# A change to a kernel

A Trainium2 kernel in raw Bass. Each change is traced through the code before it is run; then its result is given, and at the end why.

## The inputs

From the reference program:

~~~python
kernel_name = 'mk_xattn_ffn_d2_seqx_r8_2cc354'
~~~

The reference program's inputs, by name, type and shape:

~~~text
x: float32 [2, 512, 128]
ctx_1024: float32 [2, 77, 128]
L0_xattn_Wq: float32 [128, 128]
L0_xattn_bq: float32 [128]
L0_xattn_Wk: float32 [128, 128]
L0_xattn_bk: float32 [128]
L0_xattn_Wv: float32 [128, 128]
L0_xattn_bv: float32 [128]
L0_xattn_scale: float32 [1, 1, 128]
L0_ffn_Wr: float32 [8, 128]
L0_ffn_W1: float32 [8, 512, 128]
L0_ffn_W2: float32 [8, 128, 256]
L1_xattn_Wq: float32 [128, 128]
L1_xattn_Wkv: float32 [128, 256]
L1_ffn_W1: float32 [512, 128]
L1_ffn_b1: float32 [512]
L1_ffn_W2: float32 [128, 512]
L1_ffn_b2: float32 [128]
~~~

## The kernel

This version passes the check below. Parts that the changes do not touch are left out, as marked.

~~~python
import concourse.bass as bass
from concourse import mybir
from contextlib import ExitStack
import numpy as np
P = 128
B, N_TOK, C = 2, 512, 128
CTX = 77
HEADS = 16
HEAD_DIM = C // HEADS
EXPERTS, FFN = 8, 256
TILES = N_TOK // P
CHUNKS_PER_EXPERT = FFN // P
CHUNKS = EXPERTS * CHUNKS_PER_EXPERT
FF1 = 4 * C
FF1_CHUNKS = FF1 // P
# ... lines 16 to 19 left out
LN_EPS = 1e-5
# ... lines 21 to 29 left out
def build(nc, x, pack, rows, w1, w2, ternary_w, out):
# ... lines 31 to 33 left out
    with ctx:
        def sb(name, shape, dt=f32):
            return ctx.enter_context(nc.sbuf_tensor(name, shape, dt))
        def sem(name):
            return ctx.enter_context(nc.semaphore(name))
        def bank(name):
            return ctx.enter_context(nc.psum_tensor(name, [P, 512], f32))
        def per_half(name, shape, dt=f32):
            return [sb(f"{name}_{h}", shape, dt) for h in range(B)]
# ... lines 43 to 47 left out
        x_in = per_half("x_in", [P, TILES, C])
        def packed(name):
            a, b = PACK[name]
            return small[:, a:b]
        ctxT, ident = packed("ctxT"), packed("ident")
# ... lines 53 to 73 left out
        bq_inv_sp = sb("bq_inv_sp", [P, 1])
# ... lines 75 to 88 left out
        v1 = sb("v1", [CTX, B, C])
        LN = range(8)
        ln_stats = [sb(f"ln_stats_{i}", [P, TILES, 6]) for i in LN]
# ... lines 92 to 104 stand in the diff
        q_inv_eps = per_half("q_inv_eps", [P, TILES])
        den = per_half("den", [P, TILES, HEADS])
# ... lines 107 to 113 stand in the diff
        top8_at = per_half("top8_at", [P, TILES, 8], u32)
        gap = per_half("gap", [P, TILES])
        gap_tanh = per_half("gap_tanh", [P, TILES])
# ... lines 117 to 121 left out
        routeT = per_half("routeT", [2 * EXPERTS, N_TOK], f32r)
        moeT = [sb("moeT", [P, N_TOK])] * B
        x2 = per_half("x2", [P, TILES, C])
# ... lines 125 to 147 stand in the diff
        acc_ps = bank("acc_ps")
# ... lines 149 to 154 stand in the diff
        w1_in = [sem(f"w1_in_{e}") for e in range(EXPERTS)]
        w2_in = [sem(f"w2_in_{e}") for e in range(EXPERTS)]
        ones_set, powers_set, v_ones_set = sem("ones_set"), sem("powers_set"), sem("v_ones_set")
        scale_row_ps, scale_read = sem("scale_row_ps"), sem("scale_read")
# ... lines 159 to 165 left out
        k1T_ps_ready, k1T_ready = sem("k1T_ps_ready"), sem("k1T_ready")
        wqk_ps_ready, wqk_ready = sem("wqk_ps_ready"), sem("wqk_ready")
        v1_ps_ready, v1_ready = sem("v1_ps_ready"), sem("v1_ready")
# ... lines 169 to 198 stand in the diff
            sem("ff_ps_ready"), sem("gelu_ready"), sem("gelu_hi_ready"), sem("gelu_lo_ready"))
        y_ps_ready, y_ready, y_stored = sem("y_ps_ready"), sem("y_ready"), sem("y_stored")
        dve_chain, act_chain, pool_chain = sem("dve_chain"), sem("act_chain"), sem("pool_chain")
        def ln_index(layer, h, which):
            return 4 * layer + 2 * h + which
        block = ctx.enter_context(nc.Block())
        @block.sync
        def _(sp_q):
# ... lines 207 to 219 stand in the diff
                sp_q.wait_ge(y_ready, h + 1)
                sp_q.dma_start(out[:, h, :], yT[h][:, :]).then_inc(y_stored, 16)
            sp_q.wait_ge(y_stored, 16 * B)
        @block.gpsimd
        def _(pool):
            nc.gpsimd.memset(ones[:, :], 1.0).then_inc(ones_set, 1)
            nc.gpsimd.memset(half_power[:, :], 0.5).then_inc(powers_set, 1)
            nc.gpsimd.memset(neg_half_power[:, :], -0.5).then_inc(powers_set, 1)
# ... lines 228 to 236 stand in the diff
                                        ALU.pow).then_inc(k_factor_ready, 1)
            def q_root(h):
# ... lines 239 to 241 left out
            def w_lo(e):
                pool.wait_ge(w_hi_ready, 2 * e + 2)
                nc.gpsimd.tensor_tensor(w1_lo[:, e, :], w1_raw[:, e % RAW, :], w1_hi[:, e, :].bitcast(f32),
                                        ALU.subtract).then_inc(w_lo_ready, 1)
# ... lines 246 to 282 stand in the diff
                act.wait_ge(w1_in[e], 16)
                nc.scalar.activation(w1_hi[:, e, :], w1_raw[:, e % RAW, :], ACT.Copy).then_inc(w_hi_ready, 1)
                act.wait_ge(w2_in[e], 16)
                nc.scalar.activation(w2_hi[:, e, :, :], w2_raw[:, e % RAW, :, :], ACT.Copy).then_inc(w_hi_ready, 1)
# ... lines 287 to 313 left out
            def abs_sums():
                act.wait_ge(tw_in, 16)
                for i in range(2):
                    if i:
                        act.wait_ge(abs_ready, i)
# ... lines 319 to 330 stand in the diff
                nc.scalar.activation(q_sq[h][:, :], q_act[h][:, :], ACT.Square).then_inc(q_sq_ready, 1)
# ... lines 332 to 352 stand in the diff
                if n >= HL:
                    act.wait_ge(w2_done, n - HL + 1)
                nc.scalar.activation(hid_hi[n % HL][:, :], hid[n % AB][:, :], ACT.Copy).then_inc(hid_hi_ready, 1)
            def read_acc(h):
                act.wait_ge(acc_ready, h + 1)
                nc.scalar.activation(moeT[h][:, :], acc_ps[:, :], ACT.Copy).then_inc(moeT_ready, 1)
            def softmax_exp(h):
                act.wait_ge(s_shift_ready, h + 1)
                nc.scalar.activation(s_exp[h][:, :, :], s_shift[h][:, :, :], ACT.Exp,
                                     scale=float(1.0 / np.sqrt(C))).then_inc(s_exp_ready, 1)
            def read_probsT(h):
                act.wait_ge(probsT_ps_ready, h + 1)
                nc.scalar.activation(probsT[h][:, :], side1[0:CTX, :], ACT.Copy).then_inc(probsT_ready, 1)
            def ff_gelu(h, c):
                k = FF1_CHUNKS * h + c
                act.wait_ge(ff_ps_ready, k + 1)
                if h:
                    act.wait_ge(gelu_lo_ready, k - FF1_CHUNKS + 1)
# ... lines 371 to 451 stand in the diff
            links = [0]
# ... lines 453 to 456 left out
            def ln_begin(src, i):
                for t in range(TILES):
                    last = nc.vector.bn_stats(ln_stats[i][:, t, :], src[:, t, :])
                link(last)
# ... lines 461 to 473 stand in the diff
                                                    op0=ALU.max, op1=ALU.add))
# ... lines 475 to 504 left out
            def select_round():
                nc.vector.tensor_tensor(select[:, :, :],
                                        ident[0:2 * EXPERTS, 0:EXPERTS].unsqueeze(2).broadcast_to([2 * EXPERTS, EXPERTS, P]),
                                        ident[0:2 * EXPERTS, EXPERTS:2 * EXPERTS].unsqueeze(2).broadcast_to([2 * EXPERTS, EXPERTS, P]),
                                        ALU.add).then_inc(select_ready, 1)
            def q_second(h):
                dve.wait_ge(q_relu_ready, h + 1)
                nc.vector.tensor_scalar(q_act[h][:, :], q_relu[h][:, :], eps_inv_sp[:, :], None, ALU.add).then_inc(q_act_ready, 1)
            def q_third(h):
                dve.wait_ge(q_sq_ready, h + 1)
                nc.vector.tensor_tensor(q_cube[h][:, :], q_sq[h][:, :], q_act[h][:, :], ALU.mult).then_inc(q_cube_ready, 1)
            def att0_begin(h):
                dve.wait_ge(att0_ps_ready, h + 1)
                link(nc.vector.reciprocal(q_rec[h][:, :], side0[:, 0:TILES]))
                nc.vector.tensor_tensor(q_ratio[h][:, :], side0[:, TILES:2 * TILES], q_rec[h][:, :],
                                        ALU.mult).then_inc(q_ratio_ready, 1)
            def att0_end(h):
# ... lines 522 to 530 left out
                for i, ps in enumerate((side0[:, P:P + 2 * KV_COLS], side1[:, 0:2 * KV_COLS])):
                    nd = ps.rearrange("p (t c) -> p t c", t=2)[:, :, 0:C]
                    last = nc.vector.tensor_tensor(
# ... lines 534 to 536 left out
                        ALU.mult)
                last.then_inc(att0_read, 1)
                dve.wait_ge(att0_read, h + 1)
# ... lines 540 to 546 stand in the diff
                lg = side1[:, 0:TILES * EXPERTS].rearrange("p (t e) -> p t e", t=TILES)
# ... lines 548 to 554 left out
            def route_weights(h):
# ... lines 556 to 572 left out
                nc.vector.tensor_tensor(route_hl[h][:, :, EXPERTS:2 * EXPERTS], route[h][:, :, :],
                                        route_hl[h][:, :, 0:EXPERTS].bitcast(f32), ALU.subtract).then_inc(route_ready, 1)
            def route_T(h):
                dve.wait_ge(routeT_ps_ready, h + 1)
# ... lines 577 to 588 stand in the diff
                    dve.wait_ge(w2_done, n - HL + 1)
                nc.vector.tensor_tensor(hid_lo[n % HL][:, :], hid[n % AB][:, :], hid_hi[n % HL][:, :].bitcast(f32),
                                        ALU.subtract).then_inc(hid_lo_ready, 1)
# ... lines 592 to 596 left out
            def ternary(i):
# ... lines 598 to 600 left out
                nc.vector.scalar_tensor_tensor(out=tern[:, i, :], in0=tw_raw[:, i, :], scalar=t_hi[:, i:i + 1],
                                               in1=below[:, :], op0=ALU.is_gt, op1=ALU.subtract).then_inc(tern_ready, 1)
            def add_moe(h):
                dve.wait_ge(moe_ps_ready, h + 1)
                nc.vector.tensor_tensor(x2[h][:, :, :], side0[:, :].rearrange("p (t c) -> p t c", t=TILES),
                                        x1[h][:, :, :], ALU.add).then_inc(x2_ready, 1)
                dve.wait_ge(x2_ready, h + 1)
            def softmax_shift(h):
                dve.wait_ge(score_ps_ready, h + 1)
                sc = side0[:, 0:TILES * CTX].rearrange("p (t k) -> p t k", t=TILES)
# ... lines 611 to 628 stand in the diff
                                        ALU.subtract).then_inc(xn4_lo_ready, 1)
            def ff_rest(h, c):
                k = FF1_CHUNKS * h + c
                dve.wait_ge(gelu_hi_ready, k + 1)
                nc.vector.tensor_tensor(gelu_lo[c][:, :], gelu[c][:, :], gelu_hi[c][:, :].bitcast(f32),
# ... lines 634 to 713 stand in the diff
            xn4_rest(1)
            for c in range(FF1_CHUNKS):
                ff_rest(1, c)
# ... lines 717 to 726 stand in the diff
                nc.tensor.matmul(gate_ps[1][:, 0:C], ones[0:1, :], row_sb[:, 4 * C:5 * C],
# ... lines 728 to 746 left out
            def head_sums():
# ... lines 748 to 753 left out
                last.then_inc(kvh_ps_ready, 1)
# ... lines 755 to 766 stand in the diff
                pe.wait_ge(q_sq_ready, h + 1)
# ... lines 768 to 770 left out
                for t in range(TILES):
                    last = nc.tensor.matmul(side0[:, TILES + t:TILES + t + 1], q_six[h][:, t * P:(t + 1) * P], ones[:, 0:1],
# ... lines 773 to 783 stand in the diff
                pe.wait_ge(logits_read, h + 1)
# ... lines 785 to 788 left out
            def spread(g):
# ... lines 790 to 794 left out
                nc.tensor.matmul(spread_ps[:, :], select[:, e, :], routeT[h][:, :], start=True, stop=True).then_inc(spread_ready, 1)
# ... lines 796 to 821 stand in the diff
                e, c = divmod(j, CHUNKS_PER_EXPERT)
# ... lines 823 to 827 left out
                hi, lo = hid_hi[m % HL][:, :], hid_lo[m % HL][:, :]
# ... lines 829 to 831 left out
                if j == CHUNKS - 1:
                    pe.wait_ge(w2_done, m + 1)
# ... lines 834 to 840 stand in the diff
                if h == 0:
                    pe.wait_ge(tern_ready, 1)
                for t in range(TILES):
                    last = nc.tensor.transpose(side0[:, t * P:(t + 1) * P], moeT[h][:, t * P:(t + 1) * P], ident)
                last.then_inc(moe_ps_ready, 1)
            def scores(h):
                pe.wait_ge(xn3T_ready, h + 1)
                pe.wait_ge(x2_ready, h + 1)
                pe.wait_ge(wqk_ready, 1)
                for t in range(TILES):
                    last = nc.tensor.matmul(side0[:, t * CTX:(t + 1) * CTX], xn3T[h][:, t * P:(t + 1) * P],
# ... lines 852 to 860 stand in the diff
                for t in range(TILES):
                    last = nc.tensor.matmul(side0[:, t * C:(t + 1) * C], probsT[h][:, t * P:(t + 1) * P], v1[:, h, :],
# ... lines 863 to 869 stand in the diff
                    pe.wait_ge(y_ready, h)
# ... lines 871 to 873 left out
            def ff_up(h, c):
                pe.wait_ge(xn4_lo_ready, h + 1)
                pe.wait_ge(tern_ready, 2)
# ... lines 877 to 883 stand in the diff
                nc.tensor.matmul(ff_ps[c][:, :], w, xn4_lo[h][:, :], start=True, stop=False)
                nc.tensor.matmul(ff_ps[c][:, :], w, xn4_hi[h][:, :], start=False, stop=True).then_inc(ff_ps_ready, 1)
            def ff_down(h, c):
# ... lines 887 to 891 left out
                if c == FF1_CHUNKS - 1:
                    last.then_inc(y_ps_ready, 1)
# ... lines 894 to 958 stand in the diff
            for c in range(FF1_CHUNKS):
                ff_up(1, c)
            for c in range(FF1_CHUNKS):
                ff_down(1, c)
# ... lines 963 to 995 left out
~~~

## The check

Each version is built for the chip and then run in the instruction-level simulator with its race detector on. The run must end, and the outputs must be finite and agree with the reference within bounds. A version can fail by a data race, a semaphore race, a deadlock, NaN or inf, wrong values, a read of memory that it has not written, or a refusal by the build. The simulator fills memory that was never written with NaN and refuses most reads of bytes that still belong to an earlier tile.

## Change 1, to the kernel above

~~~diff
--- before.py
+++ after.py
@@ -92,13 +92,14 @@
         ln_mv = [sb(f"ln_mv_{i}", [P, TILES, 2]) for i in LN]
         ln_var = [sb(f"ln_var_{i}", [P, TILES]) for i in LN]
         ln_rstd = [sb(f"ln_rstd_{i}", [P, TILES]) for i in LN]
-        ln_out = [sb(f"ln_out_{i}", [P, TILES, C]) for i in range(2)] * 4
+        ln_out_ring = [sb(f"ln_out_{h}", [P, TILES, C]) for h in range(B)]
+        ln_out = [ln_out_ring[i // 2 % B] for i in LN]
         xn1T = per_half("xn1T", [P, N_TOK])
         q_relu = [sb("q_relu", [P, N_TOK])] * B
         q_act = [sb("q_act", [P, N_TOK])] * B
-        q_sq = [sb("q_sq", [P, N_TOK])] * B
-        q_cube = [sb("q_cube", [P, N_TOK])] * B
-        q_six = [sb("q_six", [P, N_TOK])] * B
+        q_sq = per_half("q_sq", [P, N_TOK])
+        q_cube = per_half("q_cube", [P, N_TOK])
+        q_six = per_half("q_six", [P, N_TOK])
         q_rec = per_half("q_rec", [P, TILES])
         q_ratio = per_half("q_ratio", [P, TILES])
         q_inv = per_half("q_inv", [P, TILES])
@@ -107,7 +108,6 @@
         inv_den = per_half("inv_den", [P, TILES, HEADS])
         x1 = per_half("x1", [P, TILES, C])
         att0 = x1
-        xn2T = [sb("xn2T", [P, N_TOK])] * B
         xn2_hi = per_half("xn2_hi", [P, N_TOK], f32r)
         xn2_lo = per_half("xn2_lo", [P, N_TOK], f32r)
         top8 = per_half("top8", [P, TILES, 8])
@@ -125,23 +125,22 @@
         xn3T = [sb("xn3T", [P, N_TOK])] * B
         s_max = per_half("s_max", [P, TILES])
         s_shift = [sb("s_shift", [P, TILES, CTX])] * B
-        s_exp = [sb("s_exp", [P, TILES, CTX])] * B
+        s_exp = per_half("s_exp", [P, TILES, CTX])
         s_sum = per_half("s_sum", [P, TILES])
         s_inv = per_half("s_inv", [P, TILES])
-        probs = [sb("probs", [P, TILES, CTX])] * B
         probsT = [sb("probsT", [CTX, N_TOK])] * B
-        x3 = per_half("x3", [P, TILES, C])
+        x3 = x1
         xn4_hi = per_half("xn4_hi", [P, N_TOK], f32r)
         xn4_lo = per_half("xn4_lo", [P, N_TOK], f32r)
-        yT = [q_six[0], sb("yT", [P, N_TOK])]
-        SG, SW, AB, HL = 3, 2, 2, 4
+        yT = q_six
+        SG, SW, AB, HL = 3, 3, 3, 4
         silu_g = [sb(f"silu_g_{i}", [P, N_TOK]) for i in range(SG)]
-        silu_w = [sb(f"silu_w_{i}", [P, N_TOK]) for i in range(SW)]
+        gated = [sb(f"gated_{i}", [P, N_TOK]) for i in range(SW)]
         hid = [sb(f"hid_{i}", [P, N_TOK]) for i in range(AB)]
         hid_hi = [sb(f"hid_hi_{i}", [P, N_TOK], f32r) for i in range(HL)]
         hid_lo = [sb(f"hid_lo_{i}", [P, N_TOK], f32r) for i in range(HL)]
         route_b = [sb(f"route_b_{i}", [P, N_TOK]) for i in range(2)]
-        gelu = [q_relu[0], q_act[0], q_sq[0], q_cube[0]]
+        gelu = [q_relu[0], q_act[0], q_sq[0], q_sq[1]]
         gelu_hi, gelu_lo = hid_hi, hid_lo
         gate_ps = [bank("gate_ps_0"), bank("gate_ps_1")]
         val_ps = [bank("val_ps_0"), bank("val_ps_1")]
@@ -149,6 +148,7 @@
         spread_ps = bank("spread_ps")
         side0 = bank("side0")
         side1 = bank("side1")
+        q_ps = [side1, gate_ps[1]]
         ff_ps = [gate_ps[0], gate_ps[1], val_ps[0], val_ps[1]]
         small_in, rows_in, tw_in = sem("small_in"), sem("rows_in"), sem("tw_in")
         x_loaded = [sem(f"x_loaded_{h}") for h in range(B)]
@@ -169,30 +169,28 @@
         abs_ready, abs_ps_ready, tern_ready, select_ready = (
             sem("abs_ready"), sem("abs_ps_ready"), sem("tern_ready"), sem("select_ready"))
         w_hi_ready, w_lo_ready = sem("w_hi_ready"), sem("w_lo_ready")
-        var_ready, rstd_ready, ln_ready = sem("var_ready"), sem("rstd_ready"), sem("ln_ready")
-        lnT_ps_ready = sem("lnT_ps_ready")
+        var_ready, rstd_ready, ln_ready, lnT_ps_ready = (
+            [sem(f"{name}_{i}") for i in LN] for name in ("var_ready", "rstd_ready", "ln_ready", "lnT_ps_ready"))
         xn1T_ready, q_ps_ready, q_relu_ready, q_act_ready = (
             sem("xn1T_ready"), sem("q_ps_ready"), sem("q_relu_ready"), sem("q_act_ready"))
         q_sq_ready, q_cube_ready, q_six_ready = (
             sem("q_sq_ready"), sem("q_cube_ready"), sem("q_six_ready"))
         att0_ps_ready, q_ratio_ready, q_inv_ready, att0_read = (
             sem("att0_ps_ready"), sem("q_ratio_ready"), sem("q_inv_ready"), sem("att0_read"))
-        xn2T_ready, xn2_hi_ready, xn2_lo_ready = (
-            sem("xn2T_ready"), sem("xn2_hi_ready"), sem("xn2_lo_ready"))
+        xn2_hi_ready, xn2_lo_ready = sem("xn2_hi_ready"), sem("xn2_lo_ready")
         logits_ready, logits_read, gap_ready, gap_tanh_ready = (
             sem("logits_ready"), sem("logits_read"), sem("gap_ready"), sem("gap_tanh_ready"))
         route_ready, routeT_ps_ready, routeT_ready = (
             sem("route_ready"), sem("routeT_ps_ready"), sem("routeT_ready"))
         spread_ready, route_b_ready = sem("spread_ready"), sem("route_b_ready")
         gate_ready, val_ready = sem("gate_ready"), sem("val_ready")
-        silu_ready, silu_w_ready, hid_ready = sem("silu_ready"), sem("silu_w_ready"), sem("hid_ready")
+        silu_ready, gated_ready, hid_ready = sem("silu_ready"), sem("gated_ready"), sem("hid_ready")
         hid_hi_ready, hid_lo_ready, w2_done = sem("hid_hi_ready"), sem("hid_lo_ready"), sem("w2_done")
         acc_ready, moeT_ready, moe_ps_ready, x2_ready = (
             sem("acc_ready"), sem("moeT_ready"), sem("moe_ps_ready"), sem("x2_ready"))
         xn3T_ready, score_ps_ready, s_shift_ready, s_exp_ready = (
             sem("xn3T_ready"), sem("score_ps_ready"), sem("s_shift_ready"), sem("s_exp_ready"))
-        probs_ready, probsT_ps_ready, probsT_ready = (
-            sem("probs_ready"), sem("probsT_ps_ready"), sem("probsT_ready"))
+        probsT_ps_ready, probsT_ready = sem("probsT_ps_ready"), sem("probsT_ready")
         att1_ps_ready, x3_ready = sem("att1_ps_ready"), sem("x3_ready")
         xn4_hi_ready, xn4_lo_ready = sem("xn4_hi_ready"), sem("xn4_lo_ready")
         ff_ps_ready, gelu_ready, gelu_hi_ready, gelu_lo_ready = (
@@ -207,13 +205,12 @@
             sp_q.dma_start(x_in[0][:, :, :], x[0].rearrange("(p t) c -> p t c", t=TILES)).then_inc(x_loaded[0], 16)
             sp_q.dma_start(row_sb[:, :], rows).then_inc(rows_in, 16)
             sp_q.dma_start(small[:, :], pack).then_inc(small_in, 16)
+            sp_q.dma_start(x_in[1][:, :, :], x[1].rearrange("(p t) c -> p t c", t=TILES)).then_inc(x_loaded[1], 16)
             for e in range(EXPERTS):
                 if e >= RAW:
                     sp_q.wait_ge(w_lo_ready, 2 * (e - RAW) + 2)
                 sp_q.dma_start(w1_raw[:, e % RAW, :], w1[:, e, :]).then_inc(w1_in[e], 16)
                 sp_q.dma_start(w2_raw[:, e % RAW, :, :], w2[:, e, :, :]).then_inc(w2_in[e], 16)
-                if e == 1:
-                    sp_q.dma_start(x_in[1][:, :, :], x[1].rearrange("(p t) c -> p t c", t=TILES)).then_inc(x_loaded[1], 16)
                 if e == RAW - 1:
                     sp_q.dma_start(tw_raw[:, :, :], ternary_w).then_inc(tw_in, 16)
             for h in range(B):
@@ -228,9 +225,9 @@
             nc.gpsimd.memset(v_ones[:, :, C:KV_COLS], 1.0).then_inc(v_ones_set, 1)
             pool.wait_ge(powers_set, 2)
             def rstd(i):
-                pool.wait_ge(var_ready, i + 1)
+                pool.wait_ge(var_ready[i], 1)
                 nc.gpsimd.tensor_tensor(ln_rstd[i][:, :], ln_var[i][:, :], neg_half_power[:, 0:TILES],
-                                        ALU.pow).then_inc(rstd_ready, 1)
+                                        ALU.pow).then_inc(rstd_ready[i], 1)
             def k_root():
                 pool.wait_ge(k_ratio_ready, 1)
                 nc.gpsimd.tensor_tensor(k_factor[:, :], k_ratio[:, :], half_power[0:CTX, 0:B],
@@ -246,37 +243,46 @@
                 nc.gpsimd.tensor_tensor(w2_lo[:, e, :, :], w2_raw[:, e % RAW, :, :], w2_hi[:, e, :, :].bitcast(f32),
                                         ALU.subtract).then_inc(w_lo_ready, 1)
             def weigh(n):
-                pool.wait_ge(silu_ready, n + 1)
+                pool.wait_ge(gated_ready, n + 1)
                 pool.wait_ge(route_b_ready, n // CHUNKS_PER_EXPERT + 1)
-                if n >= SW:
-                    pool.wait_ge(hid_ready, n - SW + 1)
-                nc.gpsimd.tensor_tensor(silu_w[n % SW][:, :], silu_g[n % SG][:, :],
+                if n >= AB:
+                    pool.wait_ge(hid_lo_ready, n - AB + 1)
+                nc.gpsimd.tensor_tensor(hid[n % AB][:, :], gated[n % SW][:, :],
                                         route_b[(n // CHUNKS_PER_EXPERT) % 2][:, :],
-                                        ALU.mult).then_inc(silu_w_ready, 1)
+                                        ALU.mult).then_inc(hid_ready, 1)
+            def ff_round(h, c):
+                k = FF1_CHUNKS * h + c
+                pool.wait_ge(gelu_ready, k + 1)
+                if h:
+                    pool.wait_ge(y_ps_ready, h)
+                else:
+                    pool.wait_ge(w2_done, B * CHUNKS - HL + c + 1)
+                nc.gpsimd.tensor_scalar(gelu_hi[c][:, :], gelu[c][:, :], 1.0, 0.0, ALU.mult, ALU.add).then_inc(gelu_hi_ready, 1)
             rstd(ln_index(0, 0, 0))
             k_root()
+            rstd(ln_index(0, 1, 0))
             w_lo(0)
             q_root(0)
             w_lo(1)
             rstd(ln_index(0, 0, 1))
             w_lo(2)
-            w_lo(3)
             for n in range(B * CHUNKS):
                 weigh(n)
-                if n == 0:
-                    rstd(ln_index(0, 1, 0))
-                if n in (1, 3, 5, 7):
-                    w_lo(4 + n // 2)
-                if n == 7:
+                if n % 2 == 0 and n < 10:
+                    w_lo(3 + n // 2)
+                if n == 1:
                     q_root(1)
-                if n == 9:
+                if n == 4:
                     rstd(ln_index(0, 1, 1))
-                if n == 21:
+                if n == 20:
                     rstd(ln_index(1, 0, 0))
-                if n == 28:
-                    rstd(ln_index(1, 0, 1))
             rstd(ln_index(1, 1, 0))
+            rstd(ln_index(1, 0, 1))
+            for c in range(FF1_CHUNKS):
+                ff_round(0, c)
             rstd(ln_index(1, 1, 1))
+            for c in range(FF1_CHUNKS):
+                ff_round(1, c)
         @block.scalar
         def _(act):
             def w_hi(e):
@@ -319,12 +325,12 @@
                     nc.scalar.activation(below[:, :], tw_raw[:, i, :], ACT.Abs,
                                          accum_out=abs_sum[:, i:i + 1]).then_inc(abs_ready, 1)
             def copy_T(dst, src, i, done):
-                act.wait_ge(lnT_ps_ready, i + 1)
+                act.wait_ge(lnT_ps_ready[i], 1)
                 nc.scalar.activation(dst[:, :], src[:, :], ACT.Copy).then_inc(done, 1)
             def q_first(h):
                 act.wait_ge(q_ps_ready, h + 1)
                 act.wait_ge(sp_ready, 1)
-                nc.scalar.activation(q_relu[h][:, :], side1[:, :], ACT.Relu, bias=bq_inv_sp[:, :],
+                nc.scalar.activation(q_relu[h][:, :], q_ps[h][:, :], ACT.Relu, bias=bq_inv_sp[:, :],
                                      scale=inv_sp[:, C:C + 1]).then_inc(q_relu_ready, 1)
             def q_square(h):
                 act.wait_ge(q_act_ready, h + 1)
@@ -332,21 +338,18 @@
             def q_sixth(h):
                 act.wait_ge(q_cube_ready, h + 1)
                 nc.scalar.activation(q_six[h][:, :], q_cube[h][:, :], ACT.Square).then_inc(q_six_ready, 1)
-            def xn2_round(h):
-                act.wait_ge(xn2T_ready, h + 1)
-                nc.scalar.activation(xn2_hi[h][:, :], xn2T[h][:, :], ACT.Copy).then_inc(xn2_hi_ready, 1)
             def route_tanh(h):
                 act.wait_ge(gap_ready, h + 1)
                 nc.scalar.activation(gap_tanh[h][:, :], gap[h][:, :], ACT.Tanh, scale=0.5).then_inc(gap_tanh_ready, 1)
             def silu(n):
                 act.wait_ge(gate_ready, n + 1)
                 if n >= SG:
-                    act.wait_ge(silu_w_ready, n - SG + 1)
+                    act.wait_ge(gated_ready, n - SG + 1)
                 nc.scalar.activation(silu_g[n % SG][:, :], gate_ps[n % 2][:, :], ACT.Silu).then_inc(silu_ready, 1)
             def read_spread(g):
                 act.wait_ge(spread_ready, g + 1)
                 if g >= 2:
-                    act.wait_ge(silu_w_ready, CHUNKS_PER_EXPERT * (g - 1))
+                    act.wait_ge(hid_ready, CHUNKS_PER_EXPERT * (g - 1))
                 nc.scalar.activation(route_b[g % 2][:, :], spread_ps[:, :], ACT.Copy).then_inc(route_b_ready, 1)
             def hid_round(n):
                 act.wait_ge(hid_ready, n + 1)
@@ -371,81 +374,68 @@
                 a, _b = PACK["b1"]
                 nc.scalar.activation(gelu[c][:, :], ff_ps[c][:, :], ACT.Gelu,
                                      bias=small[:, a + c:a + c + 1]).then_inc(gelu_ready, 1)
-            def ff_round(h, c):
-                k = FF1_CHUNKS * h + c
-                act.wait_ge(gelu_ready, k + 1)
-                if h:
-                    act.wait_ge(y_ps_ready, h)
-                else:
-                    act.wait_ge(w2_done, B * CHUNKS - HL + c + 1)
-                nc.scalar.activation(gelu_hi[c][:, :], gelu[c][:, :], ACT.Copy).then_inc(gelu_hi_ready, 1)
             def finish(h):
                 act.wait_ge(y_ps_ready, h + 1)
                 a, b = PACK["b2"]
                 nc.scalar.activation(yT[h][:, :], spread_ps[:, :], ACT.Identity, bias=small[:, a:b]).then_inc(y_ready, 1)
+            nc.scalar.preload_act_table_set("natural_log_exp_and_others")
             softplus()
             copy_T(xn1T[0], side0, ln_index(0, 0, 0), xn1T_ready)
             k_squares(k_div, k_sq, k_div_ready, 0, k_sq_ready)
+            q_first(0)
+            q_square(0)
             k_squares(k_cube, k_six, k_cube_ready, 1, k_six_ready)
-            q_first(0)
             w_hi(0)
-            q_square(0)
             q_sixth(0)
+            copy_T(xn1T[1], spread_ps, ln_index(0, 1, 0), xn1T_ready)
             ctx1_reads()
             w_hi(1)
+            w_hi(2)
+            q_first(1)
+            q_square(1)
+            q_sixth(1)
             wqk_read()
-            w_hi(2)
-            copy_T(xn2T[0], side0, ln_index(0, 0, 1), xn2T_ready)
-            xn2_round(0)
-            route_tanh(0)
-            w_hi(3)
+            copy_T(xn2_hi[0], side0, ln_index(0, 0, 1), xn2_hi_ready)
             for n in range(B * CHUNKS):
                 silu(n)
-                if n % CHUNKS_PER_EXPERT == 0:
+                if n == 0:
+                    route_tanh(0)
+                    w_hi(3)
+                if n % CHUNKS_PER_EXPERT == 0 and n:
                     read_spread(n // CHUNKS_PER_EXPERT)
-                if n in (0, 1, 2, 3):
-                    w_hi(4 + n)
-                if n >= 1:
-                    hid_round(n - 1)
-                if n == 3:
-                    copy_T(xn1T[1], side0, ln_index(0, 1, 0), xn1T_ready)
-                if n == 4:
-                    q_first(1)
-                if n == 5:
-                    q_square(1)
-                if n == 6:
-                    q_sixth(1)
+                if n == 1:
+                    read_spread(0)
+                if n in (2, 4, 6, 8):
+                    w_hi(3 + n // 2)
+                if n >= 2:
+                    hid_round(n - 2)
+                if n == 7:
+                    copy_T(xn2_hi[1], side0, ln_index(0, 1, 1), xn2_hi_ready)
+                if n == 9:
+                    route_tanh(1)
                 if n == 11:
-                    copy_T(xn2T[1], side0, ln_index(0, 1, 1), xn2T_ready)
-                    xn2_round(1)
-                if n == 12:
-                    route_tanh(1)
-                if n == 14:
                     abs_sums()
                 if n == 19:
                     read_acc(0)
-                if n == 23:
+                if n == 24:
                     copy_T(xn3T[0], side1, ln_index(1, 0, 0), xn3T_ready)
-                if n == 25:
+                if n == 27:
                     softmax_exp(0)
-                if n == 26:
+                if n == 29:
                     read_probsT(0)
-                if n == 30:
-                    copy_T(xn4_hi[0], side0, ln_index(1, 0, 1), xn4_hi_ready)
+            hid_round(B * CHUNKS - 2)
             hid_round(B * CHUNKS - 1)
+            read_acc(1)
+            copy_T(xn4_hi[0], side0, ln_index(1, 0, 1), xn4_hi_ready)
+            copy_T(xn3T[1], side1, ln_index(1, 1, 0), xn3T_ready)
+            softmax_exp(1)
             for c in range(FF1_CHUNKS):
                 ff_gelu(0, c)
-            read_acc(1)
-            for c in range(FF1_CHUNKS):
-                ff_round(0, c)
-            copy_T(xn3T[1], side1, ln_index(1, 1, 0), xn3T_ready)
+            read_probsT(1)
             finish(0)
-            softmax_exp(1)
-            read_probsT(1)
             copy_T(xn4_hi[1], side0, ln_index(1, 1, 1), xn4_hi_ready)
             for c in range(FF1_CHUNKS):
                 ff_gelu(1, c)
-                ff_round(1, c)
             finish(1)
         @block.vector
         def _(dve):
@@ -461,13 +451,12 @@
                 for t in range(TILES):
                     last = nc.vector.bn_aggr(ln_mv[i][:, t, :], ln_stats[i][:, t, :])
                 link(last)
-                nc.vector.tensor_scalar(ln_var[i][:, :], ln_mv[i][:, :, 1], LN_EPS, None, ALU.add).then_inc(var_ready, 1)
+                nc.vector.tensor_scalar(ln_var[i][:, :], ln_mv[i][:, :, 1], LN_EPS, None, ALU.add).then_inc(var_ready[i], 1)
             def ln_end(src, i):
-                dve.wait_ge(rstd_ready, i + 1)
-                for t in range(TILES):
-                    last = nc.vector.tensor_scalar(ln_out[i][:, t, :], src[:, t, :], ln_mv[i][:, t, 0:1],
-                                                   ln_rstd[i][:, t:t + 1], ALU.subtract, ALU.mult)
-                last.then_inc(ln_ready, 1)
+                dve.wait_ge(rstd_ready[i], 1)
+                for t in range(TILES):
+                    nc.vector.tensor_scalar(ln_out[i][:, t, :], src[:, t, :], ln_mv[i][:, t, 0:1],
+                                            ln_rstd[i][:, t:t + 1], ALU.subtract, ALU.mult).then_inc(ln_ready[i], 1)
             def softplus_end():
                 dve.wait_ge(sp_ln_ready, 1)
                 link(nc.vector.scalar_tensor_tensor(out=sp[:, :], in0=sp_in[:, :], scalar=0.0, in1=sp_ln[:, :],
@@ -540,7 +529,7 @@
                 link(nc.vector.tensor_tensor(x1[h][:, :, :], x_in[h][:, :, :], att0[h][:, :, :], ALU.add))
             def xn2_rest(h):
                 dve.wait_ge(xn2_hi_ready, h + 1)
-                nc.vector.tensor_tensor(xn2_lo[h][:, :], xn2T[h][:, :], xn2_hi[h][:, :].bitcast(f32),
+                nc.vector.tensor_tensor(xn2_lo[h][:, :], side0[:, :], xn2_hi[h][:, :].bitcast(f32),
                                         ALU.subtract).then_inc(xn2_lo_ready, 1)
             def route_top(h):
                 dve.wait_ge(logits_ready, h + 1)
@@ -577,12 +566,11 @@
                 nc.vector.tensor_copy(routeT[h][:, :], side1[0:2 * EXPERTS, :]).then_inc(routeT_ready, 1)
             def hidden(n):
                 dve.wait_ge(val_ready, n + 1)
-                dve.wait_ge(silu_w_ready, n + 1)
-                if n >= AB:
-                    dve.wait_ge(hid_hi_ready, n - AB + 1)
-                    dve.wait_ge(hid_lo_ready, n - AB + 1)
-                nc.vector.tensor_tensor(hid[n % AB][:, :], val_ps[n % 2][:, :], silu_w[n % SW][:, :],
-                                        ALU.mult).then_inc(hid_ready, 1)
+                dve.wait_ge(silu_ready, n + 1)
+                if n >= SW:
+                    dve.wait_ge(hid_ready, n - SW + 1)
+                nc.vector.tensor_tensor(gated[n % SW][:, :], val_ps[n % 2][:, :], silu_g[n % SG][:, :],
+                                        ALU.mult).then_inc(gated_ready, 1)
             def hidden_rest(n):
                 dve.wait_ge(hid_hi_ready, n + 1)
                 if n >= HL:
@@ -611,18 +599,17 @@
                 link(nc.vector.tensor_reduce(s_max[h][:, :], sc, AX.X, ALU.max))
                 nc.vector.tensor_tensor(s_shift[h][:, :, :], sc, s_max[h][:, :].unsqueeze(2).broadcast_to([P, TILES, CTX]),
                                         ALU.subtract).then_inc(s_shift_ready, 1)
-            def softmax_end(h):
+            def softmax_sum(h):
                 dve.wait_ge(s_exp_ready, h + 1)
                 link(nc.vector.tensor_reduce(s_sum[h][:, :], s_exp[h][:, :, :], AX.X, ALU.add))
                 link(nc.vector.reciprocal(s_inv[h][:, :], s_sum[h][:, :]))
-                nc.vector.tensor_tensor(probs[h][:, :, :], s_exp[h][:, :, :],
-                                        s_inv[h][:, :].unsqueeze(2).broadcast_to([P, TILES, CTX]),
-                                        ALU.mult).then_inc(probs_ready, 1)
             def add_att1(h):
                 dve.wait_ge(att1_ps_ready, h + 1)
-                nc.vector.tensor_tensor(x3[h][:, :, :], side0[:, :].rearrange("p (t c) -> p t c", t=TILES),
-                                        x2[h][:, :, :], ALU.add).then_inc(x3_ready, 1)
-                dve.wait_ge(x3_ready, h + 1)
+                for t in range(TILES):
+                    nc.vector.scalar_tensor_tensor(out=x3[h][:, t, :], in0=side0[:, t * P:(t + 1) * P],
+                                                   scalar=s_inv[h][:, t:t + 1], in1=x2[h][:, t, :],
+                                                   op0=ALU.mult, op1=ALU.add).then_inc(x3_ready, 1)
+                dve.wait_ge(x3_ready, TILES * (h + 1))
             def xn4_rest(h):
                 dve.wait_ge(xn4_hi_ready, h + 1)
                 nc.vector.tensor_tensor(xn4_lo[h][:, :], side0[:, :], xn4_hi[h][:, :].bitcast(f32),
@@ -634,80 +621,81 @@
                                         ALU.subtract).then_inc(gelu_lo_ready, 1)
             dve.wait_ge(x_loaded[0], 16)
             ln_begin(x_in[0], ln_index(0, 0, 0))
+            ln_end(x_in[0], ln_index(0, 0, 0))
             dve.wait_ge(small_in, 16)
-            ln_end(x_in[0], ln_index(0, 0, 0))
             softplus_end()
             keys_first()
+            dve.wait_ge(x_loaded[1], 16)
             keys_cube()
+            q_second(0)
+            ln_begin(x_in[1], ln_index(0, 1, 0))
+            q_third(0)
             keys_ratio()
-            q_second(0)
             keys_end()
-            q_third(0)
+            ln_end(x_in[1], ln_index(0, 1, 0))
             kv_mask()
-            select_round()
+            q_second(1)
             att0_begin(0)
+            q_third(1)
             att0_end(0)
             ln_begin(x1[0], ln_index(0, 0, 1))
+            select_round()
             ln_end(x1[0], ln_index(0, 0, 1))
-            dve.wait_ge(x_loaded[1], 16)
-            ln_begin(x_in[1], ln_index(0, 1, 0))
             xn2_rest(0)
-            route_top(0)
-            route_weights(0)
-            route_T(0)
             for n in range(B * CHUNKS):
                 hidden(n)
-                if n >= 1:
-                    hidden_rest(n - 1)
+                if n == 0:
+                    route_top(0)
                 if n == 1:
-                    ln_end(x_in[1], ln_index(0, 1, 0))
+                    route_weights(0)
+                    route_T(0)
+                if n >= 2:
+                    hidden_rest(n - 2)
+                if n == 3:
+                    att0_begin(1)
                 if n == 4:
-                    q_second(1)
-                if n == 5:
-                    q_third(1)
-                if n == 7:
-                    att0_begin(1)
-                if n == 8:
                     att0_end(1)
                     ln_begin(x1[1], ln_index(0, 1, 1))
+                if n == 5:
+                    ln_end(x1[1], ln_index(0, 1, 1))
+                if n == 8:
+                    xn2_rest(1)
+                if n == 9:
+                    route_top(1)
                 if n == 10:
-                    ln_end(x1[1], ln_index(0, 1, 1))
+                    route_weights(1)
                 if n == 12:
-                    xn2_rest(1)
-                    route_top(1)
+                    route_T(1)
                 if n == 13:
-                    route_weights(1)
-                if n == 14:
-                    route_T(1)
-                if n == 16:
                     thresholds()
                     ternary(0)
-                if n == 17:
+                if n == 14:
                     ternary(1)
                 if n == 20:
                     add_moe(0)
                     ln_begin(x2[0], ln_index(1, 0, 0))
-                if n == 22:
+                if n == 21:
                     ln_end(x2[0], ln_index(1, 0, 0))
-                if n == 24:
+                if n == 26:
                     softmax_shift(0)
-                if n == 25:
-                    softmax_end(0)
-                if n == 27:
+                if n == 28:
+                    softmax_sum(0)
+                if n == 31:
                     add_att1(0)
                     ln_begin(x3[0], ln_index(1, 0, 1))
-                if n == 29:
-                    ln_end(x3[0], ln_index(1, 0, 1))
-                if n == 30:
-                    xn4_rest(0)
+            hidden_rest(B * CHUNKS - 2)
             hidden_rest(B * CHUNKS - 1)
+            ln_end(x3[0], ln_index(1, 0, 1))
             add_moe(1)
             ln_begin(x2[1], ln_index(1, 1, 0))
+            xn4_rest(0)
             ln_end(x2[1], ln_index(1, 1, 0))
-            for c in range(FF1_CHUNKS):
+            softmax_shift(1)
+            for c in range(2):
                 ff_rest(0, c)
-            softmax_shift(1)
-            softmax_end(1)
+            softmax_sum(1)
+            for c in range(2, FF1_CHUNKS):
+                ff_rest(0, c)
             add_att1(1)
             ln_begin(x3[1], ln_index(1, 1, 1))
             ln_end(x3[1], ln_index(1, 1, 1))
@@ -717,10 +705,10 @@
         @block.tensor
         def _(pe):
             def ln_T(dst, i):
-                pe.wait_ge(ln_ready, i + 1)
-                for t in range(TILES):
+                for t in range(TILES):
+                    pe.wait_ge(ln_ready[i], t + 1)
                     last = nc.tensor.transpose(dst[:, t * P:(t + 1) * P], ln_out[i][:, t, :], ident)
-                last.then_inc(lnT_ps_ready, 1)
+                last.then_inc(lnT_ps_ready[i], 1)
             def bias_rows():
                 pe.wait_ge(ones_set, 1)
                 pe.wait_ge(rows_in, 16)
@@ -755,12 +743,18 @@
             def q_project(h):
                 pe.wait_ge(xn1T_ready, h + 1)
                 if h:
-                    pe.wait_ge(routeT_ready, h)
-                nc.tensor.matmul(side1[:, :], packed("Wq0"), xn1T[h][:, :], start=True, stop=True).then_inc(q_ps_ready, 1)
+                    pe.wait_ge(scale_read, 1)
+                    pe.wait_ge(act_chain, 1)
+                nc.tensor.matmul(q_ps[h][:, :], packed("Wq0"), xn1T[h][:, :], start=True, stop=True).then_inc(q_ps_ready, 1)
             def att0_products(h):
                 pe.wait_ge(kvh_ready, 1)
                 pe.wait_ge(q_cube_ready, h + 1)
-                pe.wait_ge(q_relu_ready, h + 1)
+                if h:
+                    pe.wait_ge(routeT_ready, h)
+                    pe.wait_ge(xn2_lo_ready, h)
+                else:
+                    pe.wait_ge(q_relu_ready, 1)
+                    pe.wait_ge(xn1T_ready, 1)
                 for t in range(TILES):
                     ps = side0[:, P + t * KV_COLS:P + (t + 1) * KV_COLS] if t < 2 else side1[:, (t - 2) * KV_COLS:(t - 1) * KV_COLS]
                     nc.tensor.matmul(ps, q_cube[h][:, t * P:(t + 1) * P], kv_heads[:, h, :], start=True, stop=True)
@@ -773,11 +767,13 @@
                                             start=True, stop=True)
                 last.then_inc(att0_ps_ready, 1)
             def router(h):
-                pe.wait_ge(xn2T_ready, h + 1)
+                pe.wait_ge(xn2_lo_ready, h + 1)
                 pe.wait_ge(att0_read, h + 1)
                 for t in range(TILES):
-                    last = nc.tensor.matmul(side1[:, t * EXPERTS:(t + 1) * EXPERTS], xn2T[h][:, t * P:(t + 1) * P],
-                                            packed("WrT"), start=True, stop=True)
+                    for part in (xn2_lo, xn2_hi):
+                        last = nc.tensor.matmul(side1[:, t * EXPERTS:(t + 1) * EXPERTS],
+                                                part[h][:, t * P:(t + 1) * P].bitcast(f32), packed("WrT"),
+                                                start=(part is xn2_lo), stop=(part is xn2_hi))
                 last.then_inc(logits_ready, 1)
             def route_turn(h):
                 pe.wait_ge(route_ready, h + 1)
@@ -796,26 +792,26 @@
             def up(ps, h, e, col, done):
                 hi, lo = w1_hi[:, e, col:col + P], w1_lo[:, e, col:col + P]
                 nc.tensor.matmul(ps, lo, xn2_hi[h][:, :], start=True, stop=False)
-                nc.tensor.matmul(ps, hi, xn2_lo[h][:, :], start=False, stop=False)
-                nc.tensor.matmul(ps, hi, xn2_hi[h][:, :], start=False, stop=True).then_inc(done, 1)
+                nc.tensor.matmul(ps, hi, xn2_hi[h][:, :], start=False, stop=False)
+                pe.wait_ge(xn2_lo_ready, h + 1)
+                nc.tensor.matmul(ps, hi, xn2_lo[h][:, :], start=False, stop=True).then_inc(done, 1)
             def chunk_up(n):
                 h, j = divmod(n, CHUNKS)
                 e, c = divmod(j, CHUNKS_PER_EXPERT)
-                pe.wait_ge(xn2_lo_ready, h + 1)
+                pe.wait_ge(xn2_hi_ready, h + 1)
                 if h == 0:
                     pe.wait_ge(w_lo_ready, 2 * e + 2)
                 if n == 0:
                     pe.wait_ge(kv_read, 1)
                     pe.wait_ge(wqk_ready, 1)
                 if n == 1:
-                    pe.wait_ge(scale_read, 1)
-                    pe.wait_ge(act_chain, 1)
+                    pe.wait_ge(q_relu_ready, 2)
                     pe.wait_ge(v1_ready, 1)
                 if n >= 2:
                     pe.wait_ge(silu_ready, n - 1)
                 up(gate_ps[n % 2][:, :], h, e, FFN + c * P, gate_ready)
                 if n >= 2:
-                    pe.wait_ge(hid_ready, n - 1)
+                    pe.wait_ge(gated_ready, n - 1)
                 up(val_ps[n % 2][:, :], h, e, c * P, val_ready)
             def chunk_down(m):
                 h, j = divmod(m, CHUNKS)
@@ -834,7 +830,7 @@
                     pe.sem_inc(acc_ready, 1)
             def ternary_sum():
                 pe.wait_ge(abs_ready, 2)
-                pe.wait_ge(xn2T_ready, B)
+                pe.wait_ge(xn2_lo_ready, B)
                 nc.tensor.matmul(side0[:, 0:2], ones[:, :], abs_sum[:, :], start=True, stop=True).then_inc(abs_ps_ready, 1)
             def moe_turn(h):
                 pe.wait_ge(moeT_ready, h + 1)
@@ -852,9 +848,9 @@
                                             wq_k1T[:, h * CTX:(h + 1) * CTX], start=True, stop=True)
                 last.then_inc(score_ps_ready, 1)
             def probs_turn(h):
-                pe.wait_ge(probs_ready, h + 1)
-                for t in range(TILES):
-                    last = nc.tensor.transpose(side1[0:CTX, t * P:(t + 1) * P], probs[h][:, t, :], ident)
+                pe.wait_ge(s_exp_ready, h + 1)
+                for t in range(TILES):
+                    last = nc.tensor.transpose(side1[0:CTX, t * P:(t + 1) * P], s_exp[h][:, t, :], ident)
                 last.then_inc(probsT_ps_ready, 1)
             def att1_products(h):
                 pe.wait_ge(probsT_ready, h + 1)
@@ -863,7 +859,7 @@
                                             start=True, stop=True)
                 last.then_inc(att1_ps_ready, 1)
             def residual_T(h):
-                pe.wait_ge(x3_ready, h + 1)
+                pe.wait_ge(x3_ready, TILES * (h + 1))
                 if h == 0:
                     pe.wait_ge(route_b_ready, B * EXPERTS)
                 else:
@@ -877,7 +873,7 @@
                 if h == 0:
                     pe.wait_ge(silu_ready, B * CHUNKS)
                     if c >= 2:
-                        pe.wait_ge(hid_ready, B * CHUNKS)
+                        pe.wait_ge(gated_ready, B * CHUNKS)
                 else:
                     pe.wait_ge(gelu_ready, c + 1)
                 w = tern[:, 0, c * P:(c + 1) * P]
@@ -894,65 +890,62 @@
             bias_rows()
             ctx0_keys_values()
             ln_T(side0, ln_index(0, 0, 0))
+            q_project(0)
             ctx1_keys_values()
-            q_project(0)
+            ln_T(spread_ps, ln_index(0, 1, 0))
+            head_sums()
+            q_project(1)
             ctx1_wq_keys()
-            head_sums()
-            pe.wait_ge(xn1T_ready, 1)
             att0_products(0)
             pe.wait_ge(att0_read, 1)
             ln_T(side0, ln_index(0, 0, 1))
-            router(0)
-            route_turn(0)
             for n in range(B * CHUNKS):
-                if n % CHUNKS_PER_EXPERT == 0:
-                    spread(n // CHUNKS_PER_EXPERT)
                 chunk_up(n)
+                if n == 0:
+                    router(0)
+                if n == 1:
+                    route_turn(0)
+                    spread(0)
+                if n % CHUNKS_PER_EXPERT == 1 and n + 1 < B * CHUNKS:
+                    spread(n // CHUNKS_PER_EXPERT + 1)
                 if n >= W2_LAG:
                     chunk_down(n - W2_LAG)
                 if n == 2:
-                    pe.wait_ge(xn2T_ready, 1)
-                    ln_T(side0, ln_index(0, 1, 0))
-                if n == 3:
-                    q_project(1)
-                if n == 7:
                     att0_products(1)
-                if n == 10:
+                if n == 6:
                     pe.wait_ge(att0_read, 2)
                     ln_T(side0, ln_index(0, 1, 1))
+                if n == 8:
+                    router(1)
                 if n == 11:
-                    router(1)
-                if n == 13:
                     route_turn(1)
-                if n == 15:
+                if n == 12:
                     ternary_sum()
                 if n == 19:
                     moe_turn(0)
-                if n == 22:
+                if n == 23:
                     pe.wait_ge(routeT_ready, 2)
                     ln_T(side1, ln_index(1, 0, 0))
-                if n == 23:
+                if n == 25:
                     scores(0)
-                if n == 25:
+                if n == 28:
                     probs_turn(0)
-                if n == 26:
+                if n == 30:
                     att1_products(0)
-                if n == 29:
-                    ln_T(side0, ln_index(1, 0, 1))
-            residual_T(0)
-            ff_up(0, 0)
-            ff_up(0, 1)
             for m in range(B * CHUNKS - W2_LAG, B * CHUNKS):
                 chunk_down(m)
-            ff_up(0, 2)
-            ff_up(0, 3)
+            residual_T(0)
+            pe.wait_ge(x3_ready, TILES)
+            ln_T(side0, ln_index(1, 0, 1))
             pe.wait_ge(xn4_lo_ready, 1)
             moe_turn(1)
             for c in range(FF1_CHUNKS):
-                ff_down(0, c)
+                ff_up(0, c)
             ln_T(side1, ln_index(1, 1, 0))
             scores(1)
             probs_turn(1)
+            for c in range(FF1_CHUNKS):
+                ff_down(0, c)
             att1_products(1)
             residual_T(1)
             ln_T(side0, ln_index(1, 1, 1))
~~~

### Trace

1. Hunks in order.
 - `ln_out` becomes a ring of two by `i // 2 % B`. `q_sq`, `q_cube`, `q_six` go per half.
 - `xn2T`, `probs` and the separate `x3` and `yT` buffers go: `x3 = x1`, `yT = q_six`.
 - `s_exp` goes per half; `SW` and `AB` become 3; `silu_w` becomes `gated`; `gelu` takes `q_sq[1]`.
 - `q_ps = [side1, gate_ps[1]]`.
 - `var_ready`, `rstd_ready`, `ln_ready`, `lnT_ps_ready` become lists of eight semaphores.
 - SP loads `x_in[1]` earlier.
 - Pool: `weigh` writes `hid`, `ff_round` moves here, and the `rstd` calls are reordered.
 - ACT: a table preload, direct `copy_T(xn2_hi…)`, and a new loop and tail.
 - DVE: `gated` in `hidden`, `softmax_sum`, scaling inside `add_att1`, and a new order.
 - PE: split router products, moved waits, and a new loop and tail.

2. Ring of `ln_out`. `ln_index` is `4 * layer + 2 * h + which`, so `i // 2 % 2` is `h`: indices 0, 1, 4, 5 use slot 0 and 2, 3, 6, 7 use slot 1. Does `ln_end` for index 1 overwrite slot 0 while PE still transposes index 0? DVE reaches it after `dve.wait_ge(att0_ps_ready, h + 1)`, and those products sit behind `ln_T(side0, ln_index(0, 0, 0))` and its copy into `xn1T[0]`. That chain closes it. For index 5 the chain runs through `xn3T_ready`, `scores(0)` and `att1_ps_ready`.

3. Expert pipeline buffers. `hidden(3)` rewrites `gated[0]` after `dve.wait_ge(hid_ready, n - SW + 1)`, value 1, so `weigh(0)` has read it. `weigh(3)` rewrites `hid[0]` after `hid_lo_ready` 1; `hidden_rest(0)` itself waited for `hid_hi_ready` 1, so both readers are done. `silu(3)` waits `gated_ready` 1. `read_spread(2)` waits `hid_ready` 2, which covers chunks 0 and 1 of `route_b[0]`. PE rewrites `val_ps[n % 2]` after `gated_ready` n-1. At n = 31 the same offsets hold.

4. Can the later lag of `hidden_rest(n - 2)` hang PE? `W2_LAG` is left out, but the version before the change has `read_acc(0)` at ACT n = 19 and `moe_turn(0)` at PE n = 19. `moe_turn(0)` there needs `chunk_down(15)` issued by n = 19, so the lag is at most 4. How small it may be depends on the left-out accumulator wait in `chunk_down`. A lag of at least 2 lets `chunk_down(m)` follow `chunk_up(m + 2)`, which `hidden_rest(m)` needs. This place rests on an unprinted number and is no finding.

5. First loop trips across engines. PE runs `chunk_up(0)`, `router(0)`, `chunk_up(1)`, `route_turn(0)`, `spread(0)`, `spread(1)`. DVE runs `hidden(0)`, `route_top(0)`, `hidden(1)`, `route_weights(0)`, `route_T(0)`. ACT runs `silu(0)`, `route_tanh(0)`, `w_hi(3)`, `silu(1)`, `read_spread(0)`. Each waits on something issued earlier by the others. Pool's `q_root(1)` at n = 1 waits for `att0_begin(1)` at DVE n = 3; `hidden(3)` needs only `hid_ready` 1 and `hidden_rest(1)` needs `weigh(1)`, both ahead of `q_root(1)`. Pool's `rstd(ln_index(0, 1, 1))` at n = 4 matches `ln_begin` at DVE n = 4, before `ln_end` at n = 5.

6. Expert weights. `n % 2 == 0 and n < 10` gives `w_lo(3)` to `w_lo(7)` at n = 0, 2, 4, 6, 8; `w_hi(4)` to `w_hi(7)` come at ACT n = 2, 4, 6, 8. Expert 7 is first needed at `chunk_up(14)`. No wait points forward here.

7. New operands. The router accumulates low then high per column group, `start` on the first, and each group finishes before the next `start` clears the bank's written-bits. That agrees with the Trainium skill's PSUM page, on which `first_mm` clears bits and leaves the data. `xn2_rest` reads `side0` after `xn2_hi_ready`, so ACT and DVE do not meet in the bank. `add_att1` has one PSUM tensor input. `ff_round` and `weigh` on Pool touch SBUF only. Banks: two gate, two val, `acc_ps`, `spread_ps`, `side0`, `side1`, eight in all.

8. Half 0 of layer 1. `rstd(ln_index(1, 0, 0))`, index 4, is at Pool n = 20 and its `ln_begin` at DVE n = 20; `ln_end` follows at n = 21. PE transposes at 23, scores at 25; softmax shift is DVE 26, exponent ACT 27, turn PE 28, read ACT 29, products PE 30, `add_att1(0)` and `ln_begin(x3[0], ln_index(1, 0, 1))` DVE 31. This sets `var_ready[5]`.

9. The tail: who supplies `rstd_ready[5]`? The old call at Pool n = 28 is removed. After the Pool loop the lines stand in this order:
 `rstd(ln_index(1, 1, 0))`
 `rstd(ln_index(1, 0, 1))`
 That is index 6, then index 5. Index 6 begins with `pool.wait_ge(var_ready[i], 1)` on `var_ready[6]`.

10. Who sets `var_ready[6]`? Only `ln_begin(x2[1], ln_index(1, 1, 0))` on DVE. The DVE tail is `hidden_rest(30)`, `hidden_rest(31)`, `ln_end(x3[0], ln_index(1, 0, 1))`, `add_moe(1)`, `ln_begin(x2[1], ln_index(1, 1, 0))`. The `ln_end` starts with `dve.wait_ge(rstd_ready[i], 1)` on `rstd_ready[5]`. So DVE waits for Pool's second call, while Pool's first call waits for DVE code behind that wait.

11. Can any engine break the circle? Each queue takes its instructions in program order; the GPSIMD and Vector queues are strict FIFO in the Trainium skill's PSUM page. `rstd` is the only printed incrementer of `rstd_ready`, and index 5 has no other call. The per-index semaphores remove the old sharing of counts but cannot reorder a queue. PE waits in `ln_T(side0, ln_index(1, 0, 1))` for `ln_ready[5]`. ACT gets past `read_acc(1)`, then stops at `copy_T(xn4_hi[0], …)`. SP waits for `y_ready`. Every engine stands still.

12. Does something fail earlier? `x3 = x1`: the last reader, `add_moe`, is followed by `dve.wait_ge(x2_ready, h + 1)`. `q_project(1)` into `gate_ps[1]` is held by `scale_read` and `act_chain`, and `chunk_up(1)` by `q_relu_ready` 2. `att0_products(1)` waits `routeT_ready` 1 and `xn2_lo_ready` 1 for `side1` and `side0`. The lines of some setup products are left out, so an earlier race there cannot be excluded. The SBUF growth is about 2 KiB per partition.

13. Weighing. The cycle between Pool's `rstd` for index 6 and DVE's `ln_end` for index 5 holds on every schedule, after the last expert chunk. No certain earlier race or refusal was found. The forecast is that the run stops with all engines waiting.

Verdict before the run: it deadlocks (chance of passing: 2 in 100).

### Result

The version deadlocked.

~~~text
DeadlockException: Deadlock detected!
simulate(): machine quiescent with 39 timeline(s) still parked — deadlock:
  core 0 I-1118: parked on SemWait { wait: SyncWait { sync_type: semaphore, id: 164, ant_name: Some("rstd_ready_5"), wait_mode: sem_ge_imm, wait_value: Some(1), wait_reg: None }, receive_overhead_ns: 7 }
  core 0 I-1927: parked on SemWait { wait: SyncWait { sync_type: semaphore, id: 172, ant_name: Some("ln_ready_5"), wait_mode: sem_ge_imm, wait_value: Some(1), wait_reg: None }, receive_overhead_ns: 29 }
[cut]
~~~

## Trying a fix

Steps 9 and 10 found it: `rstd_ready_5`, value 1, is the wait of DVE's `ln_end`; `ln_ready_5` is PE's. The message is cut. Pool needs index 5 first. A second circle lies behind it: `add_moe(1)` precedes `xn4_rest(0)`, while PE awaits `xn4_lo_ready` before `moe_turn(1)`.

~~~diff
--- before.py
+++ after.py
@@ -277,6 +277,6 @@
                 if n == 20:
                     rstd(ln_index(1, 0, 0))
+            rstd(ln_index(1, 0, 1))
             rstd(ln_index(1, 1, 0))
-            rstd(ln_index(1, 0, 1))
             for c in range(FF1_CHUNKS):
                 ff_round(0, c)
@@ -687,7 +687,7 @@
             hidden_rest(B * CHUNKS - 1)
             ln_end(x3[0], ln_index(1, 0, 1))
+            xn4_rest(0)
             add_moe(1)
             ln_begin(x2[1], ln_index(1, 1, 0))
-            xn4_rest(0)
             ln_end(x2[1], ln_index(1, 1, 0))
             softmax_shift(1)
~~~

Index 5 now needs only `ln_begin` from DVE n = 31. Then `ln_end`, PE's turn, ACT's copy and `xn4_rest(0)` follow, and `xn4_lo_ready` 1 frees `moe_turn(1)` before `add_moe(1)` waits for it. No count or buffer changes. The rest of the tail has no printed circle. A race in the tail through left-out waits, or wrong values, could still show; that risk is small. Chance of passing: 88 in 100.

The patched version passed the check.

The pass confirms that the patched tail ends with right values; on a chip it was not run. The two moves were tested only together, so the second circle rests on the printed code. The patch cures both and adds no order: `add_moe(1)` already needed `moe_turn(1)`, which PE holds behind `xn4_lo_ready`. It gives up issuing `add_moe(1)` ahead of `xn4_rest(0)`, an order that could never complete.

## Why change 1 failed

The rule, from the code plus the strict FIFO of the Vector and GpSimd queues and the program order of matmuls, both in the Trainium skill's PSUM page: a wait cannot be met by an increment queued behind it, whether directly or through another engine's wait. It decides both circles. Before the change, Pool's index 5 at `n == 28` and DVE's `xn4_rest(0)` at `n == 30` kept both orders right. A chip would hang too.

The trace in hindsight. Steps 9 to 11 decided it. The two printed waits, of DVE and PE, agree with them; Pool's wait for `var_ready[6]` is not among the printed lines and rests on the code.

The trace missed the second circle: step 10's DVE tail stops at `ln_begin` for index 6, just before `xn4_rest(0)`, and PE's `pe.wait_ge(xn4_lo_ready, 1)` before `moe_turn(1)` was never set against it. The patched version has neither circle.

Step 4 rested on the unprinted `W2_LAG`, step 12 on unprinted setup products. The stop after the expert loop settles that the early hand-offs did not hang, and the pass settles that the check finds no race in them.

To carry over. When calls are moved within engine queues, write each queue as a list of waits and increments. Follow each wait to its increment and to the waits queued before that increment, through as many engines as it takes; a path that returns to the first wait is a circle. After finding one cycle, check the remaining waits for another hidden behind it.
